# Two graph-attention and two graph-convolution layers with layer norm and residuals

A Trainium2 kernel in raw Bass, and a series of changes to it. Each change is traced through the code, then its result is given.

The kernel walks one list `T` of 128-row tiles covering four layers, and every engine runs the same window loop at its own offsets into that list. The vector engine forms the layer-norm statistics with `bn_stats` and `bn_aggr`, the Pool turns them into scale and bias, and the scalar engine writes the normalised ReLU into `z`. The rows are split into a high and a low half and transposed, on the tensor engine or, for crossed tiles, by DMA into `z_cross`, and three partial products per chunk are summed in PSUM. Edge softmax, sorting and row sums run beside the tiles in chosen windows and share `ps_e`. Order between engines, and between dependent instructions of one engine, comes from counted semaphores and each engine's in-order queue.

## The inputs

The reference program's inputs, by name, type and shape:

~~~text
x: float32 [10000, 768]
src: int32 [2500]
dst: int32 [2500]
L0_gnn_W1: float32 [768, 768]
L0_gnn_att_src1: float32 [768]
L0_gnn_att_dst1: float32 [768]
L0_gnn_b1: float32 [768]
L0_gnn_W2: float32 [768, 768]
L0_gnn_att_src2: float32 [768]
L0_gnn_att_dst2: float32 [768]
L0_gnn_b2: float32 [768]
L1_gnn_W1: float32 [768, 768]
L1_gnn_b1: float32 [768]
L1_gnn_W2: float32 [768, 768]
L1_gnn_b2: float32 [768]
~~~

## The kernel

This version passes the check below. Parts that the changes do not touch are left out, as marked.

~~~python
from contextlib import ExitStack
import concourse.bass as bass
from concourse import mybir
P = 128
F32 = mybir.dt.float32
F16 = mybir.dt.float16
I32 = mybir.dt.int32
ALU = mybir.AluOpType
ACT = mybir.ActivationFunctionType
AX_X = mybir.AxisListType.X
RMAX = bass.bass_isa.ReduceOp.max
NEG_SLOPE = 0.2
EPS = 1e-5
TINY = 1e-30
FAR = 1e30
EXPONENT = 0x7F800000
UP = 2.0 ** 12
UP_LN = 2.0 ** 10
class Tile:
    def __init__(self, g, layer, pos, mixed=False, chain=False):
        self.g, self.layer, self.pos, self.mixed, self.chain = g, layer, pos, mixed, chain
        self.slot, self.slot4 = g % 2, g % 4
        self.of = self.then = None
        self.crossed = layer == 1 and g >= FIRST_CROSSED and g % 2 == 0
        self.loaded = not (chain and layer == 4)
        self.stored = not (chain and layer >= 3)
        self.by_pool = layer == 2 or (mixed and layer > 2)
APART = 5
FIRST_CROSSED = 6
def order_of_tiles(NT, PURE, FREE, chains):
    seq, begin = [], {}
    def put(*what, **more):
        seq.append(Tile(len(seq), *what, **more))
        return seq[-1]
    def part(name, layer, first, pairs, sources):
        begin[name] = len(seq)
        open_, a, b = [], 0, 0
        while a < pairs or b < len(sources) or open_:
            if open_ and len(seq) - open_[0].g >= APART:
                one = open_.pop(0)
                one.then = put(4, one.pos, chain=True)
                one.then.of = one
            elif a < pairs and b >= min(4, len(sources)) and (b == len(sources) or a * (len(sources) - 8) <= (b - 4) * pairs):
                open_.append(put(3, first + a, chain=True))
                a += 1
            else:
                put(layer, sources[b])
                b += 1
# ... lines 49 to 68 left out
def number_tiles(seq):
    n = dict.fromkeys(("ln", "top", "k", "li", "x", "c", "r"), 0)
    per = {}
    def next_of(*key):
        per[key] = per.get(key, 0) + 1
        return per[key]
    for t in seq:
        if t.layer in (1, 3):
            t.ln = n["ln"]
            n["ln"] += 1
        else:
            t.top = n["top"]
            n["top"] += 1
        if t.layer > 1:
            t.k = n["k"]
            n["k"] += 1
        if t.crossed:
            t.xn = next_of("crossed") - 1
        else:
            t.tn = next_of("turned") - 1
# ... lines 89 to 108 left out
        if t.layer == 4:
# ... lines 110 to 115 left out
            if t.mixed:
                t.base_count = next_of("base", t.res_slot)
            if not t.chain:
                t.x1_loads = next_of("x1in", t.res_slot)
    return per
def wait(e, sem, value):
    if value > 0:
        e.wait_ge(sem, value)
def build(nc, x, src, dst, weight, att_src, att_dst, bias, out):
    N, D = x.shape
    E = src.shape[0]
    KC = D // P
    HALF = D // 2
    NT = -(-N // P)
    NP = NT * P
    LAST = N - (NT - 1) * P
    EC = -(-E // P)
    ER = -(-E // EC)
    assert ER * EC == E and EC * P == -(-E // P) * P
    EP = EC * P
    SLOTS = P - 1
    ET = EC
    assert ET * SLOTS >= E and (ET - 1) * SLOTS < E
    PAD = NP - 1
    assert PAD >= N
    FREE = (NP - E - 1) // P
    PURE = (NP - 2 * E - 1) // P
    MIXED = NT - FREE
    AGG = NP
    ROWS = NP + ET * P
    assert NP * EP <= 2 ** 25
    rank_at = {2 + (5 * c) // 3: c for c in range(EC)}
    RANKED = max(rank_at) + 2
    COUNTED = RANKED + 1
    TURNED = COUNTED + 4
    ORDER = TURNED + 4
    EACH = 4
    SCATTERED = ORDER + -(-NT // EACH)
    ORDERED = SCATTERED + 5
    MASKS = ORDER + 3
    assert ORDERED + 8 < NT
    CHAINS = (14, 10)
    KEEP = 6
    GATS = (1, 2)
    T, begin = order_of_tiles(NT, PURE, FREE, CHAINS)
    totals = number_tiles(T)
    G = len(T)
    def tile(w, k):
        return T[w + k] if 0 <= w + k < G else None
    rows_at = {(t.layer, t.pos): t for t in T}
    EDGES = {1: begin["2"] + 2, 2: begin["3"] + 2}
# ... lines 167 to 170 left out
    def gat_of(w):
        for layer, b in EDGES.items():
            if b <= w <= b + 2 * ET:
                j, r = divmod(w - b, 2)
                return layer, (j if j < ET else None), (j - 1 if r == 0 and j > 0 else None), r == 0
        return None
    def rows_of(layer):
        return [max([t.row_count for t in T if t.layer == layer and t.stored and t.slot == s] + [0]) * 16 for s in range(2)]
    FROM = {1: 0, 2: PURE, 3: PURE, 4: PURE}
    table = {n: nc.dram_tensor(f"rows_{n}", [ROWS - FROM[n] * P, D], F32).ap() for n in (1, 2, 3, 4)}
    pure_rows = nc.dram_tensor("pure_rows", [PURE * P, D], F32).ap()
    pos_of = nc.dram_tensor("pos_of", [NP, 1], I32).ap()
    dst_rows = nc.dram_tensor("dst_rows", [2 * ET, P], F32).ap()
    meta_rows = nc.dram_tensor("meta_rows", [NP, 3], F32).ap()
    x1_rows = nc.dram_tensor("x1_rows", [NP, D], F32).ap()
    base_rows = nc.dram_tensor("base_rows", [MIXED * P, D + 1], F32).ap()
    ctx = ExitStack()
    with ctx:
        def sb(name, shape, dt=F32):
            return ctx.enter_context(nc.sbuf_tensor(name, shape, dt))
        def sem(name):
            return ctx.enter_context(nc.semaphore(name))
# ... lines 193 to 286 left out
        ps_z = ctx.enter_context(nc.psum_tensor("ps_z", [P, 2, 512], F32))
        ps_h = [ctx.enter_context(nc.psum_tensor(f"ps_h{s}", [P, 2, 512], F32)) for s in range(2)]
        ps_e = ctx.enter_context(nc.psum_tensor("ps_e", [P, 2, 512], F32))
        SPLIT = HALF + 1
# ... lines 291 to 385 left out
        def psum_pair(t):
            return t[:, :, 0:HALF]
        def pair(t):
            return t[:, :].rearrange("p (a n) -> p a n", a=2)
        def pair3(t):
            return t[:, :, :].rearrange("p (a c) n -> p a (c n)", a=2)
        def w_part(c):
            return w_raw[:, c * D:(c + 1) * D]
        def input_of(t):
            if t.layer == 1:
                return x_rows_in[t.in_slot]
            if t.layer == 3 and t.chain:
                return x1_keep[t.c % KEEP]
            return pre[t.slot]
        def table_tile(layer, pos):
            rows, at = (table[layer], pos - FROM[layer]) if pos >= FROM[layer] else (pure_rows, pos)
            return rows[at * P:(at + 1) * P, :]
# ... lines 403 to 409 left out
        def x_read(e, t):
            if t.crossed:
                e.wait_ge(half_ready, t.xn + 1)
            else:
                e.wait_ge(z_ready, t.g + 1)
        def z_free(e, t):
            if t.g >= 2:
                ago = T[t.g - 2]
                if ago.crossed:
                    e.wait_ge(rest_ready, ago.xn + 1)
                else:
                    e.wait_ge(z_turned, ago.tn + 1)
        @block.sync
        def _(sp):
# ... lines 424 to 427 left out
            def row_of(v):
                return bass.AP(v.tensor, v.offset, [[0, P], [1, v.shape[0]]])
# ... lines 430 to 433 left out
            def cross_half(t):
                s = t.xn % KEEP
                sp.wait_ge(half_ready, t.xn + 1)
                if t.xn >= KEEP:
                    sp.wait_ge(h_ready, t.g - KEEP + 1)
                sp.dma_start_transpose(z_cross[s][:, 0:KC, :], z_half[t.xn % 3][:, 0:D]).then_inc(half_crossed[s], 16)
            def cross_rest(t):
                s = t.xn % KEEP
                sp.wait_ge(rest_ready, t.xn + 1)
                sp.dma_start_transpose(z_cross[s][:, KC:2 * KC, :], z_half[t.xn % 3][:, D:2 * D]).then_inc(rest_crossed[s], 16)
            def load(t):
                rows_free(sp, t)
# ... lines 446 to 448 left out
            def store(t):
                sp.wait_ge(row_ready, t.g + 1)
                sp.dma_start(table_tile(t.layer, t.pos), row_out[t.slot][:, :]).then_inc(row_stored[t.slot], 16)
            def load_x1(t):
                of = rows_at[(3, t.pos)]
                sp.wait_ge(x1_stored[of.slot], of.x1_count * 16)
                wait(sp, res_stored[t.res_slot], t.res_before * 16)
                wait(sp, base_stored[t.res_slot], t.base_before * 16)
                sp.dma_start(res[t.res_slot][:, 0:D], x1_rows[t.pos * P:(t.pos + 1) * P, :]).then_inc(x1_loaded[t.res_slot], 16)
            def store_x1(t):
                sp.wait_ge(x1_ready, t.x + 1)
                sp.dma_start(x1_rows[t.pos * P:(t.pos + 1) * P, :], pre[t.slot][:, :]).then_inc(x1_stored[t.slot], 16)
            def edge_store(layer, h, j):
                if layer in GATS:
                    sp.wait_ge(e_out_ready, h + 1)
                else:
                    sp.wait_ge(edge_done, h + 3)
                sp.dma_start(table_tile(layer, NT + j), e_out[:, :]).then_inc(e_stored, 16)
            def window(w):
                t = tile(w, 4)
                if t and t.loaded and not t.by_pool and not t.crossed:
                    (load_x if t.layer == 1 else load)(t)
                t = tile(w, 6)
                if t and t.crossed:
                    load_x(t)
                t = tile(w, -1)
                if t and t.stored:
                    store(t)
                t = tile(w, 2)
                if t and t.crossed:
                    cross_rest(t)
                t = tile(w, 3)
                if t and t.crossed:
                    cross_half(t)
                t = tile(w, 1)
                if t and t.layer == 4 and not t.chain:
                    load_x1(t)
                t = tile(w, 3)
                if t and t.layer == 3 and not t.chain:
                    store_x1(t)
                t = tile(w, -1)
                if t and t.layer == 4 and t.mixed:
                    sp.wait_ge(res_ready, t.r + 1)
                    sp.dma_start(base_rows[(t.pos - FREE) * P:(t.pos - FREE + 1) * P, :], res[t.res_slot][:, :]).then_inc(base_stored[t.res_slot], 16)
                if gat := gat_of(w):
                    layer, _, before, _ = gat
                    if before is not None:
                        edge_store(layer, before + (layer - 1) * ET, before)
                if w - 1 in plain_at:
                    j = plain_at[w - 1]
                    edge_store(3, j + 2 * ET, j)
# ... lines 500 to 504 left out
            def load_params():
                for n in (1, 2, 3, 4):
                    sp.dma_start(bias_bc[n][:, :], row_of(bias[n])).then_inc(params_loaded, 16)
            def load_atts(layer):
                if layer > 1:
# ... lines 510 to 512 left out
            def store_positions():
                sp.wait_ge(pos_ready, 1)
                sp.dma_start(pos_of.rearrange("(h l) a -> h (l a)", l=P), pos_t[0:NT, :]).then_inc(pos_stored, 16)
            def store_dst():
                sp.wait_ge(dst_turned, 1)
                sp.dma_start(dst_rows, rows_t[0:2 * ET, :]).then_inc(dst_stored, 16)
# ... lines 519 to 525 left out
            def load_meta():
                sp.wait_ge(meta_stored, NT * 16)
                sp.dma_start(meta_t[0:NT, :], meta_rows.rearrange("(h l) a -> h (l a)", l=P)).then_inc(meta_loaded, 16)
# ... lines 529 to 560 left out
        def _(pool):
            def gather(to, idx, rows, done):
                pool.indirect_dma_start(out=to, out_offset=None, in_=rows,
                                        in_offset=bass.IndirectOffsetOnAxis(ap=idx, axis=0)).then_inc(done, 16)
# ... lines 565 to 568 left out
            def norm_factors(t):
                s, k = t.slot4, t.ln
                pool.wait_ge(mean_var, k + 1)
                nc.gpsimd.tensor_scalar(veps[s][:, :], mv[s][:, 1:2], EPS, UP_LN ** -2, ALU.add, ALU.mult).then_inc(var_eps, 1)
                pool.wait_ge(var_eps, k + 1)
                nc.gpsimd.tensor_tensor(rstd[s][:, :], veps[s][:, :], half_neg[:, :], ALU.pow).then_inc(rstd_done, 1)
                pool.wait_ge(rstd_done, k + 1)
                nc.gpsimd.tensor_scalar(nmr[s][:, :], mv[s][:, 0:1], rstd[s][:, 0:1], -1.0, ALU.mult, ALU.mult).then_inc(norm_ready, 1)
            def load(t):
                if t.by_pool:
                    if t.mixed and t.pos == FREE:
                        pool.wait_ge(e_stored, 16 * ((t.layer - 1) * ET + 1))
                    rows_free(pool, t)
                    rows = ROWS if t.mixed else NP
# ... lines 583 to 591 left out
                if t.layer == 3:
                    ago = next((p for p in reversed(T[:t.g]) if p.layer == 3 and (t.x - p.x) == 2), None)
                    if ago is not None:
                        pool.wait_ge(in_used, ago.k + 1)
                    gather(row_x[t.x % 2][:, :], perm_x[:, t.pos:t.pos + 1], x, x_ready[t.x % 2])
            def rows_complete(layer):
                for s, v in enumerate(rows_of(layer)):
                    pool.wait_ge(row_stored[s], v)
            def store_result(t):
                pool.wait_ge(res_ready, t.r + 1)
                scatter(out, perm_out[:, t.pos:t.pos + 1], res[t.res_slot][:, 0:D], res_stored[t.res_slot], N - 1)
# ... lines 603 to 608 left out
            def find_positions(j):
                gather(pos_src[:, j:j + 1], sorted_src[:, j:j + 1], pos_of, pos_found)
                gather(pos_dst[:, j:j + 1], sorted_dst_i[:, j:j + 1], pos_of, pos_found)
# ... lines 612 to 630 left out
            def last_store(j):
                s = j % 2
                pool.wait_ge(edge_done, j + (3 * ET + 3))
                wait(pool, f_stored[1 - s], (j + 1) // 2 * 16)
                scatter(out, sorted_dst_i[:, j:j + 1], last_out[s], f_stored[s], N - 1)
            def window(w):
                t = tile(w, 4)
                if t:
                    load(t)
                t = tile(w, -1)
                if t and t.layer == 4:
                    store_result(t)
                if gat := gat_of(w):
                    layer, j, _, first = gat
                    if first and j is not None and j + 1 < ET:
                        edge_rows(layer, j + 1)
                for layer, at in ((3, plain_at), (4, last_at)):
                    if w in at and 4 <= at[w] + 3 < ET:
                        sum_rows(layer, at[w] + 3)
                    for k in range(2):
                        if w == min(at) - 2 + k:
                            if k == 0:
                                (plain_rows_free if layer == 3 else last_rows_free)()
                            sum_rows(layer, 2 * k)
                            sum_rows(layer, 2 * k + 1)
                t = tile(w, 3)
                if t and t.layer in (1, 3) and not t.crossed:
                    norm_factors(t)
                t = tile(w, 4)
                if t and t.crossed:
                    norm_factors(t)
                if w - 1 in last_at:
                    last_store(last_at[w - 1])
            def sqrt_degree():
                pool.wait_ge(sqrt_in, 1)
                nc.gpsimd.tensor_tensor(dinv[:, :], perm_f[:, 2, :], work[:, 2, :], ALU.pow).then_inc(sqrt_done, 1)
# ... lines 667 to 679 left out
            for w in range(-4, G + 1):
                if w == ORDER:
                    pool.wait_ge(places_ready, 1)
                if w == ORDERED + 1:
                    pool.wait_ge(perm_ready, 1)
                if w == begin["2"] + 2:
                    sqrt_degree()
# ... lines 687 to 701 left out
        def _(act):
            def split_w(layer, c):
# ... lines 704 to 707 left out
                nc.scalar.activation(w_hi[w_of[layer]][:, c, :], w_part(c), ACT.Copy,
                                     scale=w_scale[:, layer - 1, 3:4]).then_inc(w_hi_ready, 1)
            def evict(t):
                act.wait_ge(h_ready, t.g + 1)
# ... lines 712 to 719 left out
                if t.layer == 1:
                    scale = w_scale[:, 0, 0:1]
                else:
                    act.wait_ge(grow_ready, t.k + 1)
                    scale = grow[t.slot4][:, 0:1]
                nc.scalar.activation(pair(row_out[t.slot]), psum_pair(ps_h[t.slot]), ACT.Copy, scale=scale).then_inc(row_ready, 1)
            def upper_parts(t):
                act.wait_ge(z_turned, t.tn + 1)
                wait(act, h_ready, t.g - 1)
                nc.scalar.activation(pair3(z_hi[t.slot]), psum_pair(ps_z), ACT.Copy).then_inc(z_hi_ready, 1)
            def make_z(t):
                z_free(act, t)
                if t.layer in (1, 3):
                    act.wait_ge(norm_ready, t.ln + 1)
                    if t.layer == 1:
                        act.wait_ge(x_loaded[t.in_slot], t.in_count * 16)
                    nc.scalar.activation(z[t.slot][:, :], input_of(t)[:, :], ACT.Relu, bias=nmr[t.slot4][:, 0:1],
                                         scale=rstd[t.slot4][:, 0:1]).then_inc(z_ready, 1)
                else:
                    act.wait_ge(shrink_ready, t.top + 1)
                    nc.scalar.activation(z[t.slot][:, :], input_of(t)[:, :], ACT.Relu,
                                         scale=shrink[t.slot4][:, 0:1]).then_inc(z_ready, 1)
            def make_half(t):
                if t.xn >= 3:
                    ago = t.xn - 3
                    act.wait_ge(half_crossed[ago % KEEP], (ago // KEEP + 1) * 16)
                nc.scalar.activation(z_half[t.xn % 3][:, 0:D], input_of(t)[:, :], ACT.Relu, bias=nmr[t.slot4][:, 0:1],
                                     scale=rstd[t.slot4][:, 0:1]).then_inc(half_ready, 1)
            def window(w):
                gat = gat_of(w)
                if gat:
                    layer, now, before, first = gat
                    h0 = (layer - 1) * ET
                if gat and before is not None:
                    weights_turn(before + h0)
                if t := tile(w, -1):
                    evict(t)
                t = tile(w, 1)
                if t and not t.crossed:
                    upper_parts(t)
                t = tile(w, 2)
                if t and not t.crossed:
                    make_z(t)
                t = tile(w, 3)
                if t and t.crossed:
                    make_z(t)
                    make_half(t)
                if gat and first and now is not None:
                    carry(layer, now)
                if gat and before is not None:
                    divide(before + h0)
                if gat and not first and now is not None:
                    weights(now + h0)
                if w in plain_at:
                    sum_carry(3, plain_at[w])
                if w in last_at:
                    sum_carry(4, last_at[w])
# ... lines 777 to 783 left out
            def weights(h):
                act.wait_ge(negmax_ready, h + 1)
                nc.scalar.activation(e_wt[:, :], e_arg[:, :], ACT.Exp, bias=e_negmax[:, 0:1])
                nc.scalar.activation(e_self[:, :], lrelu[:, 1:2], ACT.Exp, bias=e_negmax[:, 0:1]).then_inc(weights_done, 1)
            def weights_turn(h):
                act.wait_ge(weights_turned, h + 1)
                nc.scalar.activation(e_wt_t[:, :], e_small, ACT.Copy).then_inc(weights_ready, 1)
            def divide(h):
                act.wait_ge(den_inv, h + 1)
                act.wait_ge(e_stored, (h + 1) * 16)
                nc.scalar.activation(e_out[:, :], e_tmp[:, :], ACT.Copy, scale=e_den[:, 1:2]).then_inc(e_out_ready, 1)
            def sum_carry(layer, j):
                to = last_src[j % 4]
# ... lines 797 to 812 left out
        def _(pe):
            def turn(t):
                pe.wait_ge(z_ready, t.g + 1)
                wait(pe, z_lo_ready, t.tn)
                for c in range(KC):
                    last = nc.tensor.transpose(ps_z[:, c // 3, (c % 3) * P:(c % 3 + 1) * P],
# ... lines 819 to 821 left out
            def products(t, side_step):
                s = t.slot
                if t.crossed:
                    k = t.xn % KEEP
                    pe.wait_ge(half_crossed[k], (t.xn // KEEP + 1) * 16)
                    pe.wait_ge(rest_crossed[k], (t.xn // KEEP + 1) * 16)
                    zh, zl = z_cross[k][:, 0:KC, :], z_cross[k][:, KC:2 * KC, :]
                else:
                    pe.wait_ge(z_lo_ready, t.tn + 1)
                    zh, zl = z_hi[s][:, :, :], z_lo[s][:, :, :]
                wait(pe, row_ready, t.g - 1)
                hi, lo = w_hi[w_of[t.layer]], w_lo[w_of[t.layer]]
                for c in range(KC):
                    if t.g == first_use[t.layer]:
                        pe.wait_ge(w_ready, (t.layer - 1) * KC + c + 1)
                    for zp, wp in ((zh, hi), (zh, lo), (zl, hi)):
                        for a in range(2):
# ... lines 839 to 845 left out
            def rank_mm(c):
                slot = c % 2
                pe.wait_ge(onehot_ready, c + 1)
                o = onehot[:, slot, :]
                nc.tensor.matmul(sort_ps, o[:, 0:P], sorts[:, slot, :], start=False, stop=False, skip_group_check=True)
# ... lines 851 to 854 left out
            def score_of_rows(h):
                pe.wait_ge(diag_ready, h + 1)
                pe.wait_ge(carry_ready, h + 1)
                pe.wait_ge(edge_done, h + 2)
                nc.tensor.matmul(e_small, ones[:, :], e_diag[:, :], start=True, stop=True,
                                 skip_group_check=True).then_inc(score_rows, 1)
            def window(w):
                t = tile(w, 1)
                if t and not t.crossed:
                    turn(t)
                gat = gat_of(w)
                def side_step(k):
                    if k == 0:
                        if w == COUNTED:
                            prefixes()
                        if w == TURNED:
                            turn_positions()
                        if w == ORDERED - 1:
                            turn_meta()
                        for layer, at in max_at.items():
                            if w == at:
                                all_max(layer)
                    if gat and k == 0:
                        layer, now, before, first = gat
                        if before is not None:
                            edge_mm(layer, before)
                        elif not first and now is not None:
                            score_of_rows(now + (layer - 1) * ET)
                    if w in plain_at and k == 1:
                        sum_mm(3, plain_at[w])
                    if w in last_at and k == 1:
                        sum_mm(4, last_at[w])
                if t := tile(w, 0):
                    products(t, side_step)
                if w - 1 in rank_at:
                    rank_mm(rank_at[w - 1])
                if gat and not gat[3] and gat[1] is not None:
                    pe.wait_ge(weights_done, gat[1] + (gat[0] - 1) * ET + 1)
                    nc.tensor.transpose(e_small, e_wt[:, :], ident[:, :]).then_inc(weights_turned, 1)
            def edge_mm(layer, j):
                h, slot = j + (layer - 1) * ET, j % 2
                pe.wait_ge(carry_ready, h + 1)
                pe.wait_ge(weights_ready, h + 1)
                weights = e_wt_t[:, :]
                nc.tensor.matmul(e_lo, weights, eg[slot][:, 0:SPLIT], start=True, stop=True, skip_group_check=True)
                nc.tensor.matmul(e_hi, weights, eg[slot][:, SPLIT:D + 1], start=True, stop=True,
                                 skip_group_check=True).then_inc(e_summed, 1)
            def sum_mm(layer, j):
                h = j + (layer - 1) * ET
                rows = last_src[j % 4]
                pe.wait_ge(mask_ready, ET)
                pe.wait_ge(carry_ready, h + 1)
                pe.wait_ge(edge_done, h + 2)
                nc.tensor.matmul(e_lo, same_t[:, j, :], rows[:, 0:SPLIT], start=True, stop=True, skip_group_check=True)
                nc.tensor.matmul(ps_e[:, 1, 0:D - SPLIT], same_t[:, j, :], rows[:, SPLIT:D], start=True, stop=True,
                                 skip_group_check=True).then_inc(e_summed, 1)
            def all_max(layer):
                pe.wait_ge(w_max, layer)
                if layer == 3:
                    pe.wait_ge(perm_ready, 1)
                nc.tensor.matmul(w_max_ps, ones[:, :], w_diag, start=True, stop=True, skip_group_check=True).then_inc(w_max_all, 1)
            def clear():
                for a in range(2):
                    last = nc.tensor.matmul(ps_e[:, a, :], e_out[:, 0:P], zeros, start=True, stop=True, skip_group_check=True)
                return last
            def prefixes():
                pe.wait_ge(mid_in, 1)
                fc = flag_cnt[:, :, :].rearrange("p a n -> p (a n)")
                nc.tensor.matmul(ps_e[:, 0, 0:3 * NT], upper[:, :], fc, start=True, stop=True, skip_group_check=True)
                nc.tensor.matmul(ps_e[:, 1, 0:3 * NT], ones[:, :], fc, start=True, stop=True, skip_group_check=True)
                nc.tensor.transpose(ps_e[0:2 * ET, 0, 256:256 + P], dst_both[:, :, :].rearrange("p a t -> p (a t)"),
                                    ident[:, :]).then_inc(mid_mm, 1)
            def turn_positions():
                pe.wait_ge(mid_in, 2)
                nc.tensor.transpose(ps_e[0:NT, 0, 0:P], work[:, 0, :], ident[:, :]).then_inc(mid_mm, 1)
            def turn_meta():
                pe.wait_ge(meta_loaded, 16)
                rows = meta_t[0:NT, :].rearrange("t (p k) -> t k p", k=3)
                for k in range(3):
                    last = nc.tensor.transpose(ps_e[:, 0, k * NT:(k + 1) * NT], rows[:, k, :], ident[0:NT, 0:NT])
                last.then_inc(mid_mm, 1)
            pe.wait_ge(consts_ready, 2)
            clear().then_inc(mid_mm, 1)
            for w in range(-4, G + 1):
                if w == 0:
                    all_max(1)
                window(w)
        @block.vector
        def _(dve):
            steps = [0]
            def step(ins):
                steps[0] += 1
                ins.then_inc(setup_step, 1)
                dve.wait_ge(setup_step, steps[0])
            V = nc.vector
            def max_w(layer, c):
                dve.wait_ge(w_loaded[c], 16 * layer)
                part = V.tensor_reduce(w_top[:, layer - 1, c:c + 1], w_part(c), AX_X, ALU.max, apply_absolute_value=True)
                if c == KC - 1:
                    step(part)
                    step(V.tensor_reduce(w_scale[:, layer - 1, 0:1], w_top[:, layer - 1, :], AX_X, ALU.max))
                    V.tensor_scalar(w_diag, ident[:, :], w_scale[:, layer - 1, 0:1], None, ALU.mult).then_inc(w_max, 1)
            def scale_w(layer):
                sc = w_scale[:, layer - 1, :]
                dve.wait_ge(w_max_all, layer)
                step(V.tensor_reduce(sc[:, 1:2], w_max_ps, AX_X, ALU.max))
                step(V.tensor_scalar(sc[:, 1:2], sc[:, 1:2], TINY, None, ALU.max))
                step(V.tensor_scalar(sc[:, 2:3].bitcast(I32), sc[:, 1:2].bitcast(I32), EXPONENT, None, ALU.bitwise_and))
                step(V.tensor_scalar(sc[:, 2:3], sc[:, 2:3], 1.0 / UP, None, ALU.mult))
                if layer == 1:
                    V.tensor_scalar(sc[:, 0:1], sc[:, 2:3], 1.0 / UP_LN, None, ALU.mult)
                V.reciprocal(sc[:, 3:4], sc[:, 2:3]).then_inc(w_scaled, 1)
            def low_w(layer, c):
                dve.wait_ge(w_hi_ready, (layer - 1) * KC + c + 1)
                V.scalar_tensor_tensor(w_lo[w_of[layer]][:, c, :], w_part(c), w_scale[:, layer - 1, 3:4],
                                       w_hi[w_of[layer]][:, c, :], ALU.mult, ALU.subtract).then_inc(w_ready, 1)
            def loaded(t):
                dve.wait_ge((x_loaded if t.layer == 1 else pool_loaded if t.by_pool else sp_loaded)[t.in_slot], t.in_count * 16)
            def statistics(t, rows):
                s = t.slot
                wait(dve, mean_var, t.ln - 1)
                for a in range(2):
                    last = V.bn_stats(bn[s][:, 6 * a:6 * a + 6], rows[:, a * HALF:(a + 1) * HALF])
                last.then_inc(stats_done, 1)
                dve.wait_ge(stats_done, t.ln + 1)
                V.bn_aggr(mv[t.slot4][:, :], bn[s][:, :]).then_inc(mean_var, 1)
            def prepare_first(t):
                loaded(t)
                statistics(t, x_rows_in[t.in_slot])
            def prepare_third(t):
                to = input_of(t)
                loaded(t)
                dve.wait_ge(x_ready[t.x % 2], (t.x // 2 + 1) * 16)
                wait(dve, z_ready, t.g - 1)
                if not t.chain:
                    wait(dve, x1_stored[t.slot], t.x1_before * 16)
                V.tensor_tensor(to[:, :], row_in[t.in_slot][:, :], row_x[t.x % 2][:, :], ALU.add).then_inc(in_used, 1)
                dve.wait_ge(in_used, t.k + 1)
                V.tensor_tensor(to[:, :], to[:, :], bias_bc[2][:, :], ALU.add).then_inc(x1_ready, 1)
                dve.wait_ge(x1_ready, t.x + 1)
                statistics(t, to)
                V.tensor_scalar(grow[t.slot4][:, :], dinv_grow[:, 0, t.pos:t.pos + 1], 1.0, None, ALU.mult).then_inc(grow_ready, 1)
            def prepare_even(t):
                s, s4 = t.slot, t.slot4
                if t.loaded:
                    loaded(t)
                    rows = row_in[t.in_slot]
                else:
                    dve.wait_ge(row_ready, t.of.g + 1)
                    rows = row_out[t.of.slot]
                wait(dve, z_ready, t.g - 1)
                wait(dve, x1_stored[s], t.x1_before * 16)
                b = bias_bc[t.layer - 1]
                if t.layer == 4 and t.mixed:
# ... lines 1009 to 1018 left out
                dve.wait_ge(top_kept, t.top + 1)
                V.reciprocal(shrink[s4][:, :], topc[s4][:, :]).then_inc(shrink_ready, 1)
                by = w_scale[:, 1, 2:3] if t.layer == 2 else dinv_grow[:, 1, t.pos:t.pos + 1]
                V.tensor_scalar(grow[s4][:, :], topc[s4][:, :], by, None, ALU.mult).then_inc(grow_ready, 1)
# ... lines 1023 to 1025 left out
            def low_rows(t):
                half = z_half[t.xn % 3]
                dve.wait_ge(half_ready, t.xn + 1)
                if t.xn >= 3:
                    ago = t.xn - 3
                    dve.wait_ge(rest_crossed[ago % KEEP], (ago // KEEP + 1) * 16)
                V.tensor_tensor(half[:, D:2 * D], z[t.slot][:, :], half[:, 0:D], ALU.subtract).then_inc(rest_ready, 1)
            def result(t):
                to = res[t.res_slot]
                dve.wait_ge(row_ready, t.g + 1)
                if t.chain:
                    wait(dve, res_stored[t.res_slot], t.res_before * 16)
                    wait(dve, base_stored[t.res_slot], t.base_before * 16)
                    V.tensor_tensor(to[:, 0:D], row_out[t.slot][:, :], x1_keep[t.of.c % KEEP][:, :], ALU.add).then_inc(x1_used, 1)
                else:
# ... lines 1041 to 1060 left out
            def edge_scores(layer, j):
                h, slot = j + (layer - 1) * ET, j % 2
                wait(dve, weights_done, h)
                V.tensor_scalar(score[:, :], dots[:, 0:2], dots[:, 2:3], None, ALU.add).then_inc(score_done, 1)
                dve.wait_ge(score_done, h + 1)
                V.scalar_tensor_tensor(lrelu[:, :], score[:, :], NEG_SLOPE, score[:, :], ALU.mult, ALU.max).then_inc(lrelu_done, 1)
                dve.wait_ge(lrelu_done, h + 1)
                V.tensor_copy(lrelu[0:1, 0:1], e_max[1 - slot][0:1, :]).then_inc(score_fixed, 1)
                dve.wait_ge(score_fixed, h + 1)
                V.tensor_scalar(e_diag[:, :], ident[:, :], lrelu[:, 0:1], None, ALU.mult).then_inc(diag_ready, 1)
            def edge_max(layer, j):
                h, slot = j + (layer - 1) * ET, j % 2
                dve.wait_ge(score_rows, h + 1)
                V.tensor_tensor(e_arg[:, :], e_small, far_mask[:, j, :], ALU.add).then_inc(arg_done, 1)
                dve.wait_ge(arg_done, h + 1)
                V.tensor_reduce(e_top[:, :], e_arg[:, :], AX_X, ALU.max).then_inc(top_done, 1)
                dve.wait_ge(top_done, h + 1)
                V.tensor_tensor(e_max[slot][:, :], e_top[:, :], lrelu[:, 1:2], ALU.max).then_inc(max_done, 1)
                dve.wait_ge(max_done, h + 1)
                V.tensor_scalar(e_negmax[:, :], e_max[slot][:, :], -1.0, None, ALU.mult).then_inc(negmax_ready, 1)
            def edge_sums(layer, j):
# ... lines 1082 to 1090 left out
                else:
                    dve.wait_ge(e_stored, (h + 1) * 16)
                    base = last_base[j % 4]
                    V.tensor_tensor(e_out[:, 0:SPLIT], base[:, 0:SPLIT], e_lo, ALU.add)
                    V.tensor_tensor(e_out[:, SPLIT:D], base[:, SPLIT:D], ps_e[:, 1, 0:D - SPLIT], ALU.add).then_inc(edge_done, 1)
            def rank_column(c):
                slot = c % 2
                col = slice(c, c + 1)
                dve.wait_ge(onehot_used, c + 1)
                k = c * 4
                V.tensor_scalar(row_cmp, row_key, e_f[:, 2, col], 0.0, ALU.is_lt, ALU.add, accum_out=e_rank[:, 0, 0:1]).then_inc(ranks_step, 1)
                dve.wait_ge(ranks_step, k + 1)
                V.tensor_scalar(e_rank[:, 3, :], tile_ends[:, :], e_rank[:, 0, 0:1], 0.0, ALU.is_le, ALU.add,
                                accum_out=e_rank[:, 1, 0:1]).then_inc(ranks_step, 1)
                dve.wait_ge(ranks_step, k + 2)
                V.tensor_scalar(e_rank[:, 2, 0:1], e_rank[:, 1, 0:1], -float(SLOTS), e_rank[:, 0, 0:1], ALU.mult, ALU.add).then_inc(ranks_step, 1)
                dve.wait_ge(ranks_step, k + 3)
                o = onehot[:, slot, :]
                V.tensor_scalar(o[:, 0:P], iota_m1[:, :], e_rank[:, 2, 0:1], None, ALU.is_equal).then_inc(ranks_step, 1)
                for n in range(4):
                    V.tensor_scalar(sorts[:, slot, n * ET:(n + 1) * ET], iota_c[:, 0:ET], e_rank[:, 1, 0:1], e_f[:, 3 + n, col],
                                    ALU.is_equal, ALU.mult)
                V.tensor_scalar(o[:, P:2 * P], iota_c[:, :], e_f[:, 3, col], None, ALU.is_equal)
                V.tensor_scalar(o[:, 2 * P:2 * P + NT], iota_c[:, 0:NT], e_f[:, 4, col], None, ALU.is_equal)
                V.tensor_scalar(o[:, 3 * P:4 * P], iota_c[:, :], e_f[:, 5, col], None, ALU.is_equal)
                V.tensor_scalar(o[:, 4 * P:4 * P + NT], iota_c[:, 0:NT], e_f[:, 6, col], None, ALU.is_equal)
                dve.wait_ge(ranks_step, k + 4)
                V.tensor_copy(o[:, 0:1], o[:, P - 1:P]).then_inc(onehot_ready, 1)
# ... lines 1119 to 1149 left out
            def other_sums():
                for k in range(3, len(reaches)):
                    add_reach(k)
            def node_positions():
# ... lines 1154 to 1157 left out
                A, C, B = (before[:, k, :] for k in range(3))
# ... lines 1159 to 1196 left out
            def order_complete():
# ... lines 1198 to 1207 left out
                for s in range(2):
                    step(V.memset(eg[s][:, D:D + 1], 1.0))
                dve.sem_inc(perm_ready, 1)
            def degrees():
                dve.wait_ge(params_loaded, 16 * 4)
# ... lines 1213 to 1221 left out
            def grow3():
                step(V.tensor_scalar(dinv_grow[:, 0, :], dinv[:, :], w_scale[:, 2, 2:3], 1.0 / UP_LN, ALU.mult, ALU.mult))
            def grow4():
                step(V.tensor_scalar(dinv_grow[:, 1, :], dinv[:, :], w_scale[:, 3, 2:3], None, ALU.mult))
# ... lines 1226 to 1242 left out
            def last_result(j):
                s, base = j % 2, last_base[j % 4]
                dve.wait_ge(e_summed, j + (3 * ET + 1))
                wait(dve, f_stored[s], (j // 2) * 16)
                by = base[:, D:D + 1]
                to = last_out[s]
# ... lines 1249 to 1251 left out
            def window(w):
                gat = gat_of(w)
                t = tile(w, -1)
                if t and t.layer == 4:
                    result(t)
                t = tile(w, 1)
                if t and not t.crossed:
                    low_parts(t)
                t = tile(w, 2)
                if t and t.crossed:
                    low_rows(t)
                if w == -1:
                    scale_w(1)
                    for c in range(KC):
                        low_w(1, c)
                if gat:
                    layer, now, before, first = gat
                    if first and now is not None:
                        edge_dots(layer, now, (0, 1))
                    if before is not None:
                        edge_sums(layer, before)
                    if first and now is not None:
                        edge_dots(layer, now, (2,))
                        edge_scores(layer, now)
                    if not first and now is not None:
                        edge_max(layer, now)
                t = tile(w, 3)
                if t and not t.crossed:
                    (prepare_first if t.layer == 1 else prepare_third if t.layer == 3 else prepare_even)(t)
                t = tile(w, 4)
                if t and t.crossed:
                    prepare_first(t)
                if w in rank_at:
                    rank_column(rank_at[w])
                if MASKS <= w < MASKS + ET:
                    mask_make(w - MASKS)
                if w in plain_at:
                    edge_sums(3, plain_at[w])
                if w in last_at:
                    last_result(last_at[w])
            V.memset(e_src[:, :], PAD)
            V.memset(e_dst[:, :], PAD)
            for s in range(2):
                V.memset(e_max[s][:, :], 0.0)
            V.memset(row_cmp[:, E:EP].bitcast(I32), PAD).then_inc(graph_padded, 1)
            dve.sem_inc(edge_done, 2)
            dve.sem_inc(onehot_used, 2)
            dve.wait_ge(consts_ready, 2)
            for w in range(-4, G + 1):
                if w == -1:
                    for c in range(KC):
                        max_w(1, c)
                if w == 1:
                    graph_columns()
                for layer, top_from, low_from in ((2, 19, TURNED + 6), (3, MASKS + 12, begin["2"] + 43), (4, begin["2m"] + 4, begin["3"] + 1)):
                    if top_from <= w < top_from + KC:
                        max_w(layer, w - top_from)
# ... lines 1309 to 1339 left out
_INS = ["x", "src", "dst", "L0_gnn_W1", "L0_gnn_att_src1", "L0_gnn_att_dst1", "L0_gnn_b1", "L0_gnn_W2", "L0_gnn_att_src2",
        "L0_gnn_att_dst2", "L0_gnn_b2", "L1_gnn_W1", "L1_gnn_b1", "L1_gnn_W2", "L1_gnn_b2"]
def kernel(**inputs):
# ... lines 1343 to 1348 left out
    for name in _INS:
        v = _np.ascontiguousarray(inputs[name])
        arrays[f"in_{name}"] = v
        a[name] = nc.dram_tensor(f"in_{name}", v.shape, _mybir.dt.from_np(v.dtype), kind="ExternalInput").ap()
    out = nc.dram_tensor("out", inputs["x"].shape, _mybir.dt.float32, kind="ExternalOutput").ap()
# ... lines 1354 to 1360 left out
~~~

## The check

Each version is built for the chip and then run in the instruction-level simulator with its race detector on. The run must end, and the outputs must be finite and agree with the reference within bounds. A version can fail by a data race (a PSUM bank conflict among them), a semaphore race, a deadlock, NaN or inf, wrong values, a read of memory that it has not written, or a refusal by the build. The simulator fills memory that was never written with NaN and refuses most reads of bytes that still belong to an earlier tile.

## Change 1, to the kernel above

~~~diff
--- before.py
+++ after.py
@@ -21,7 +21,7 @@
         self.g, self.layer, self.pos, self.mixed, self.chain = g, layer, pos, mixed, chain
         self.slot, self.slot4 = g % 2, g % 4
         self.of = self.then = None
-        self.crossed = layer == 1 and g >= FIRST_CROSSED and g % 2 == 0
+        self.crossed = layer == 1 and g >= FIRST_CROSSED
         self.loaded = not (chain and layer == 4)
         self.stored = not (chain and layer >= 3)
         self.by_pool = layer == 2 or (mixed and layer > 2)
@@ -910,8 +910,6 @@
                                  skip_group_check=True).then_inc(e_summed, 1)
             def all_max(layer):
                 pe.wait_ge(w_max, layer)
-                if layer == 3:
-                    pe.wait_ge(perm_ready, 1)
                 nc.tensor.matmul(w_max_ps, ones[:, :], w_diag, start=True, stop=True, skip_group_check=True).then_inc(w_max_all, 1)
             def clear():
                 for a in range(2):
@@ -972,7 +970,6 @@
                 dve.wait_ge((x_loaded if t.layer == 1 else pool_loaded if t.by_pool else sp_loaded)[t.in_slot], t.in_count * 16)
             def statistics(t, rows):
                 s = t.slot
-                wait(dve, mean_var, t.ln - 1)
                 for a in range(2):
                     last = V.bn_stats(bn[s][:, 6 * a:6 * a + 6], rows[:, a * HALF:(a + 1) * HALF])
                 last.then_inc(stats_done, 1)
@@ -1281,6 +1278,9 @@
                 t = tile(w, 4)
                 if t and t.crossed:
                     prepare_first(t)
+                t = tile(w, 3)
+                if t and not t.crossed:
+                    (prepare_first if t.layer == 1 else prepare_third if t.layer == 3 else prepare_even)(t)
                 if w in rank_at:
                     rank_column(rank_at[w])
                 if MASKS <= w < MASKS + ET:
~~~

The change crosses every layer-1 tile from `FIRST_CROSSED`, drops the `perm_ready` wait in `all_max` and the `mean_var` wait in `statistics`, and adds a dispatch for uncrossed tiles after the crossed one in the vector `window`. Two things are to be checked: whether `bn[s]` is rewritten only after its `bn_aggr` has read it, and whether each tile's preparation advances `stats_done` and `mean_var` exactly as its waits count.

The vector `window` already sends an uncrossed `tile(w, 3)` to its preparation, and the added lines send the same tile there again. At w = -3 that tile is T[0], slot 0. Its first pass writes `bn[0]` with two `bn_stats`, waits for `stats_done` 1 and issues `bn_aggr`, which reads `bn[0]`. `tile(-3, 4)` is T[1], below `FIRST_CROSSED`, so nothing comes between. The second pass waits only in `loaded(t)`, on a load already counted, and issues `bn_stats` into `bn[0]`. The vector engine has waited for the first pass's `bn_stats`, not for its `bn_aggr`, whose `mean_var` no printed vector line now awaits. The write races with that read.

The waits count one increment per `t.ln`, but T[0] now leaves `stats_done` and `mean_var` at 2. T[1]'s wait for 2 therefore no longer covers its own `bn_stats`, a second fault, met later because T[1] is prepared at w = -2. The dropped `perm_ready` wait touches `all_max(3)`, which needs `w_max` 3, raised only after window `MASKS + 12` begins.

Verdict: it fails with a data race.

Result: the version failed with a data race.

~~~text
RaceCondition: Single-core race (core 0)
WRITE(bn0) without proper synchronization with prior op READ(bn0) which is DVE instruction #8, but this WRITE is only synchronized with DVE instructions through #7.
Prior Instruction I-23472 : DVE BNStatsAggregate wait:S[stats_done]>=1 out=[dt.float32@mv0_set:[[2, 128], [1, 2]]] in=[dt.float32@bn0_set:[[12, 128], [1, 12]]]  update:S[mean_var]++1
Current Instruction I-23474 : DVE BNStats wait:S[x_loaded0]>=16 out=[dt.float32@bn0_set:[[12, 128], [1, 6]]] in=[dt.float32@row_in0_set:[[768, 128], [1, 384]]] 
~~~

## Change 2, to the kernel above

~~~diff
--- before.py
+++ after.py
@@ -21,7 +21,7 @@
         self.g, self.layer, self.pos, self.mixed, self.chain = g, layer, pos, mixed, chain
         self.slot, self.slot4 = g % 2, g % 4
         self.of = self.then = None
-        self.crossed = layer == 1 and g >= FIRST_CROSSED and g % 2 == 0
+        self.crossed = layer == 1 and g >= FIRST_CROSSED
         self.loaded = not (chain and layer == 4)
         self.stored = not (chain and layer >= 3)
         self.by_pool = layer == 2 or (mixed and layer > 2)
@@ -972,7 +972,6 @@
                 dve.wait_ge((x_loaded if t.layer == 1 else pool_loaded if t.by_pool else sp_loaded)[t.in_slot], t.in_count * 16)
             def statistics(t, rows):
                 s = t.slot
-                wait(dve, mean_var, t.ln - 1)
                 for a in range(2):
                     last = V.bn_stats(bn[s][:, 6 * a:6 * a + 6], rows[:, a * HALF:(a + 1) * HALF])
                 last.then_inc(stats_done, 1)
~~~

The change makes every layer-1 tile from `FIRST_CROSSED` on a crossed one, odd tiles included, and removes the `mean_var` wait at the head of `statistics`. Two things are to be checked: whether each slot of `z_half` and `z_cross` is rewritten only after its last reader has finished, and whether `bn[s]` is overwritten only after the `bn_aggr` that reads it is complete.

`make_half` and `low_rows` fill `z_half[t.xn % 3]`; the two transposes and `low_rows` read it. The slot's earlier user is xn - 3. `make_half` waits for that tile's `half_crossed`, and `make_z`, just ahead of it, waits in `z_free` for `rest_ready` of T[g - 2], which covers `low_rows` of xn - 3. `low_rows` waits for `rest_crossed` of xn - 3. `z_cross` has `KEEP` = 6 slots, and the tile numbered xn - 6 is T[g - 6]. `sp.wait_ge(h_ready, t.g - KEEP + 1)` asks for g - 5 finished products, T[0] to T[g - 6]. `cross_rest` is issued one window later, behind that wait.

At w = 2 T[5] is prepared, then T[6]; T[7] follows at w = 3. `bn[g % 2]` was last read by `bn_aggr` of T[g - 2]. T[g - 1] then waits on `stats_done` for its own `bn_stats`, which stand behind that `bn_aggr` in a queue the Trainium skill (PSUM — Partial Sum Buffer) calls strict FIFO. A layer-3 tile waits on `x1_ready` for its own addition, likewise behind every earlier `bn_aggr`.

Verdict: it passes the check.

Result: the version passed the check.

## Change 3, on top of change 2

~~~diff
--- before.py
+++ after.py
@@ -910,8 +910,6 @@
                                  skip_group_check=True).then_inc(e_summed, 1)
             def all_max(layer):
                 pe.wait_ge(w_max, layer)
-                if layer == 3:
-                    pe.wait_ge(perm_ready, 1)
                 nc.tensor.matmul(w_max_ps, ones[:, :], w_diag, start=True, stop=True, skip_group_check=True).then_inc(w_max_all, 1)
             def clear():
                 for a in range(2):
@@ -1274,12 +1272,12 @@
                         edge_scores(layer, now)
                     if not first and now is not None:
                         edge_max(layer, now)
+                t = tile(w, 4)
+                if t and t.crossed:
+                    prepare_first(t)
                 t = tile(w, 3)
                 if t and not t.crossed:
                     (prepare_first if t.layer == 1 else prepare_third if t.layer == 3 else prepare_even)(t)
-                t = tile(w, 4)
-                if t and t.crossed:
-                    prepare_first(t)
                 if w in rank_at:
                     rank_column(rank_at[w])
                 if MASKS <= w < MASKS + ET:
~~~

The change removes the layer-3 wait on `perm_ready` from `all_max` and, in the vector `window`, places the crossed `prepare_first` ahead of the preparation of uncrossed tiles. Two things are to be checked: whether the layer-3 write of `w_max_ps` follows all earlier use of those PSUM bytes, and whether `statistics` runs in the order of `t.ln` that its `stats_done` wait counts.

`all_max(3)` now starts on `pe.wait_ge(w_max, layer)` alone. The removed line held the tensor engine behind `dve.sem_inc(perm_ready, 1)` in `order_complete`, and that wait is gone. The third `w_max` increment, however, is issued only after window `MASKS + 12` begins, far behind window 2.

At w = 1 the vector engine prepares T[4], slot 0: two `bn_stats`, a wait for `stats_done` 5, then `bn_aggr` reading `bn[0]`. At w = 2 `tile(2, 4)` is T[6], crossed, also slot 0, and it now goes ahead of T[5]. `prepare_first` waits only for the load, since the version it starts from has no `mean_var` wait. T[5]'s wait for `stats_done` 6, whose `bn_stats` would stand behind T[4]'s `bn_aggr`, now comes after T[6]. So `bn_stats` writes `bn[0]` with nothing ordering it behind that read: a data race.

T[6] next waits for `stats_done` 7 with six increments issued, from T[0] to T[4] and itself; T[5]'s sits behind the wait. That deadlock is a second fault, but the racing `bn_stats` precede the wait.

Verdict: it fails with a data race.

Result: the version failed with a data race.

~~~text
RaceCondition: Single-core race (core 0)
WRITE(bn0) without proper synchronization with prior op READ(bn0) which is DVE instruction #55, but this WRITE is only synchronized with DVE instructions through #54.
Prior Instruction I-23555 : DVE BNStatsAggregate wait:S[stats_done]>=5 out=[dt.float32@mv0_set:[[2, 128], [1, 2]]] in=[dt.float32@bn0_set:[[12, 128], [1, 12]]]  update:S[mean_var]++1
Current Instruction I-23559 : DVE BNStats wait:S[x_loaded2]>=32 out=[dt.float32@bn0_set:[[12, 128], [1, 6]]] in=[dt.float32@row_x0_set:[[768, 128], [1, 384]]] 
~~~

## Change 4, on top of change 2

~~~diff
--- before.py
+++ after.py
@@ -972,6 +972,7 @@
                 dve.wait_ge((x_loaded if t.layer == 1 else pool_loaded if t.by_pool else sp_loaded)[t.in_slot], t.in_count * 16)
             def statistics(t, rows):
                 s = t.slot
+                wait(dve, mean_var, t.ln - 1)
                 for a in range(2):
                     last = V.bn_stats(bn[s][:, 6 * a:6 * a + 6], rows[:, a * HALF:(a + 1) * HALF])
                 last.then_inc(stats_done, 1)
~~~

The change puts back, at the head of `statistics`, the wait on `mean_var` for `t.ln - 1`, in the version where every layer-1 tile from `FIRST_CROSSED` is crossed. Two things are to be checked: whether `mean_var` can always reach `t.ln - 1` through `bn_aggr` instructions issued earlier, and whether tiles are prepared in the order of `t.ln` where crossed and uncrossed tiles meet.

`mean_var` rises by one per call of `statistics`, from `bn_aggr`. A tile numbered ln has ln such calls ahead of it on the vector queue and asks for ln - 1; for ln 0 and 1 `wait` emits nothing. Each earlier `bn_aggr` needs only `stats_done` from the `bn_stats` just before it, so no increment hangs on work behind the wait. In layer 1 the count ln - 1 names `bn_aggr` of T[g - 2], the last reader of `bn[g % 2]`. In layer 3 the slot still follows g, and the `x1_ready` wait for the tile's own addition covers every earlier `bn_aggr`, the queue being strict FIFO by the Trainium skill (PSUM — Partial Sum Buffer).

Each tile meets one condition only: uncrossed at w = g - 3, crossed at w = g - 4, with the uncrossed call first in a window. T[4] comes at w = 1, T[5] then T[6] at w = 2, and T[7] at w = 3, where `tile(3, 3)` is the crossed T[6]. After a last crossed T[m] at m - 4, T[m + 1] comes at m - 2. The numbers only rise, so `stats_done` ln + 1 always includes the tile's own `bn_stats`.

Verdict: it passes the check.

Result: the version passed the check.
